# A change to a kernel

A Trainium2 kernel in raw Bass. Each change is traced through the code before it is run; then its result is given, and at the end why.

## The inputs

From the reference program:

~~~python
kernel_name = 'mk_adaln_attn_ffn_d1_seqx_r8_8c3dda'
~~~

The reference program's inputs, by name, type and shape:

~~~text
x: float32 [8, 256, 128]
cond_8: float32 [8, 8]
L0_cond_skill_gate: float32 [8, 128, 512]
L0_cond_skill_up: float32 [8, 128, 512]
L0_cond_skill_down: float32 [8, 512, 128]
L0_cond_shared_gate: float32 [128, 512]
L0_cond_shared_up: float32 [128, 512]
L0_cond_shared_down: float32 [512, 128]
L0_attn_Wq: float32 [128, 128]
L0_attn_bq: float32 [128]
L0_attn_Wdown: float32 [128, 32]
L0_attn_bdown: float32 [32]
L0_attn_Wup: float32 [32, 256]
L0_attn_bup: float32 [256]
L0_attn_Wout: float32 [128, 128]
L0_attn_bout: float32 [128]
L0_cond2_W_base: float32 [128, 128]
L0_cond2_b_base: float32 [128]
L0_cond2_As: float32 [8, 16, 128]
L0_cond2_Bs: float32 [8, 128, 16]
L0_ffn_switch_w: float32 [128, 8]
L0_ffn_switch_b: float32 [8]
L0_ffn_w1: float32 [8, 128, 512]
L0_ffn_b1: float32 [8, 512]
L0_ffn_w2: float32 [8, 512, 128]
L0_ffn_b2: float32 [8, 128]
~~~

## The kernel

This version passes the check below. Parts that the changes do not touch are left out, as marked.

~~~python
from contextlib import ExitStack
import concourse.bass as bass
from concourse import mybir
F32 = mybir.dt.float32
F32R = mybir.dt.float32r
BF16 = mybir.dt.bfloat16
U32 = mybir.dt.uint32
I32 = mybir.dt.int32
ACT = mybir.ActivationFunctionType
ALU = mybir.AluOpType
AX = mybir.AxisListType.X
B, S, D = 8, 256, 128
T = B * S
E, F = 8, 512
NH, DH = 16, 8
LAT = 32
TOP_K, MOE_LAYERS = 2, 12
FC = F // 128
TT = T // 128
SLOT_TILES = TT + E - 1
SLOTS = SLOT_TILES * 128
PROB, IDX, ROW = 2 * D, 2 * D + 1, 2 * D + 2
NO_TOKEN = 1 << 20
RING = 6
LEAD = SLOT_TILES % RING
HOT_W = F + FC + D
FFN_W = HOT_W + F
FIELDS = [("switch_b", E), ("cond_rows", B), ("wq", D), ("wq_swap", D), ("wk", D), ("wk_swap", D), ("wv", D),
          ("wdown", LAT), ("bdown", 1), ("wout", D), ("bout", 1), ("wbase", D),
          ("bbase", 1), ("lora_a", D), ("lora_b", D), ("switch_w", E), ("cos", 4 * D), ("sin", 4 * D), ("ident", D),
          ("earlier_row", D), ("falling", E), ("ramp", TT), ("before", E * E), ("slot_tile", SLOT_TILES)]
AT, CONST_W = {}, 0
# ... lines 33 to 35 left out
def adaln_program(nc, x_t, cond, experts, ffn, consts, query_bias, token_ids, out):
    ctx = ExitStack()
    with ctx:
        first = ctx.enter_context(ExitStack())
        def sb(name, shape, dt=F32, at=ctx):
            return at.enter_context(nc.sbuf_tensor(name, shape, dt))
        def sem(name):
            return ctx.enter_context(nc.semaphore(name))
        gu_bank = [ctx.enter_context(nc.psum_tensor(f"gu_bank{i}", [128, 2, 512], F32)) for i in (0, 1)]
        y_bank, x0, x1, x2 = [ctx.enter_context(nc.psum_tensor(n, [128, 512], F32)) for n in ("y_bank", "x0", "x1", "x2")]
        slot_dram = nc.dram_tensor("slot_dram", [SLOTS, ROW], F32).ap()
# ... lines 47 to 49 left out
        fw = sb("fw", [128, 3 * 7 * F])[:, 0:E * FFN_W].rearrange("p (e w) -> p e w", e=E)
# ... lines 51 to 53 left out
        xt = sb("xt", [128, T])
        def const(name, rows=128):
            a, w = AT[name]
            return c[0:rows, a:a + w]
# ... lines 58 to 67 left out
        xt_hi = sb("xt_hi", [128, T], F32R)
        xt_lo = sb("xt_lo", [128, T], F32R)
# ... lines 70 to 82 left out
        qk_prod = sb("qk_prod", [128, 2, NH, NH, DH])
# ... lines 84 to 114 left out
        slot = sb("slot", [128, TT], U32)
        ended = sb("ended", [128, SLOT_TILES, E])
        owner_f = sb("owner_f", [128, SLOT_TILES])
        owner = sb("owner", [128, SLOT_TILES], U32)
        empty = sb("empty", [128, ROW])
        srow = [pv_prod[:].rearrange("p a b c d -> p (a b c d)")[:, i * ROW:(i + 1) * ROW] for i in range(RING)]
        hot = [qk_prod[:].rearrange("p a b c d -> p (a b c d)")[:, i * HOT_W:(i + 1) * HOT_W] for i in range(RING)]
        st = [hid[:, 2, i * 128:(i + 1) * 128] for i in (0, 1)]
        fh = [gelu[:, i, :].rearrange("p (k s) -> p k s", k=FC) for i in (0, 1)]
        y1 = [hid[:, i, 0:D] for i in (0, 1)]
        z = [hid[:, i, D:2 * D] for i in (0, 1)]
        cond_in, x_in, const_in, ids_in = sem("cond_in"), sem("x_in"), sem("const_in"), sem("ids_in")
        gu_in = [sem(f"gu_in{k}") for k in range(3)]
        down_in = [sem(f"down_in{k}") for k in range(3)]
        empty_out = sem("empty_out")
        rt, r_expd, chosen_done, weight_done = sem("rt"), sem("r_expd"), sem("chosen_done"), sem("weight_done")
        x_hi_done, x_lo_done = sem("x_hi_done"), sem("x_lo_done")
        gu_hi_done = [sem(f"gu_hi_done{k}") for k in range(3)]
        gu_lo_done = [sem(f"gu_lo_done{k}") for k in range(3)]
        slot_used = [sem(f"slot_used{k}") for k in range(3)]
        gu_mm, gelu_done, hid_done, down_mm = (
            sem(n) for n in ("gu_mm", "gelu_done", "hid_done", "down_mm"))
        lora_done, eff_mm, eff_done, w_now_done = sem("lora_done"), sem("eff_mm"), sem("eff_done"), sem("w_now_done")
        ones_set, bias_in, bias_done, bias_placed = sem("ones_set"), sem("bias_in"), sem("bias_done"), sem("bias_placed")
# ... lines 139 to 146 left out
        row_in, stored = ([sem(f"{n}{i}") for i in range(RING)] for n in ("row_in", "stored"))
        def wait(eng, semaphore, value):
            if not (isinstance(value, int) and value <= 0):
                eng.wait_ge(semaphore, value)
        def at(i, o):
            return RING * i + o
        def fills(i, o):
            return 16 * (i + o // RING) + 16
        def tiles(eng, lead, end, body):
            for t in range(lead):
                body(0, t)
            with eng.Fori(0, (end - lead) // RING) as i:
                for j in range(RING):
                    body(i, lead + j)
        def pipeline(eng, step):
            for n in range(3):
                step(n)
            with eng.Fori(3, B) as n:
                step(n)
            for n in range(B, B + 3):
                step(n)
        def has(n, lag):
            return not isinstance(n, int) or 0 <= n - lag < B
        UNITS = [(k, half) for k in (2, 0, 1) for half in (0, 1)]
        NU = len(UNITS)
        def used_by(b, k):
            return (b - 1) * NU + UNITS.index((k, 1)) + 1 if not (isinstance(b, int) and b == 0) else 0
        g_bank = [gu_bank[i][:, 0, :] for i in (0, 1)]
        u_bank = [gu_bank[i][:, 1, :] for i in (0, 1)]
        h_bank, st_bank, fy_bank = g_bank, [x0, x1], [x2, y_bank]
        block = ctx.enter_context(nc.Block())
        @block.sync
        def _(sp):
            sp.dma_start(cb[:].rearrange("p b e -> p (b e)"), cond).then_inc(cond_in, 16)
            sp.dma_start(xt[:], x_t).then_inc(x_in, 16)
            sp.dma_start(gu[2][:], experts[E, :, 0:2 * F]).then_inc(gu_in[2], 16)
            sp.dma_start(down[2][:], experts[E, :, 2 * F:3 * F]).then_inc(down_in[2], 16)
            sp.wait_ge(chosen_done, 1)
            def expert_load(b, k):
                e = sp.value_load(chosen[0:1, b, k:k + 1] if isinstance(b, int) else
                                  chosen[:].rearrange("p b e -> p (b e)")[0:1, bass.ds(b * 8 + k, 1)],
                                  min_val=0, max_val=E - 1)
                src = experts[bass.ds(e, 1)].rearrange("a p f -> p (a f)")
                wait(sp, gu_hi_done[k], b)
                wait(sp, gu_lo_done[k], b)
                sp.dma_start(gu[k][:], src[:, 0:2 * F]).then_inc(gu_in[k], 16)
                wait(sp, slot_used[k], b)
                sp.dma_start(down[k][:], src[:, 2 * F:3 * F]).then_inc(down_in[k], 16)
            expert_load(0, 0)
            sp.dma_start(c[:], consts).then_inc(const_in, 16)
            sp.dma_start(bias_in_f[:], query_bias).then_inc(bias_in, 16)
            sp.dma_start(ids[:], token_ids).then_inc(ids_in, 16)
            expert_load(0, 1)
            sp.wait_ge(bias_done, 3)
            for i in range(3):
                sp.dma_start(bias_rows[i:i + 1, :], bias_split[:, i, :]).then_inc(bias_placed, 16)
            with sp.Fori(1, B) as b:
                expert_load(b, 0)
                expert_load(b, 1)
            sp.wait_ge(slot_used[1], B)
            for e in range(E):
                sp.dma_start(fw[:, e, :], ffn[e]).then_inc(ffn_in, 16)
            sp.wait_ge(scattered, 16 * TT)
            def ffn_load(i, o):
                q = o % RING
                wait(sp, stored[q], fills(i, o - RING))
                sp.dma_start(srow[q], slot_dram[bass.ds(at(i, o) * 128, 128), :]).then_inc(row_in[q], 16)
            tiles(sp, LEAD + RING, SLOT_TILES, ffn_load)
            for t in range(SLOT_TILES - RING, SLOT_TILES):
                sp.wait_ge(stored[t % RING], fills(0, t))
        @block.gpsimd
        def _(pool):
            nc.gpsimd.memset(ones_b[:], 1.0).then_inc(ones_set, 1)
            nc.gpsimd.memset(lat[:], 1.0).then_inc(ones_set, 1)
            nc.gpsimd.memset(empty[:], 0.0).then_inc(ones_set, 1)
            pool.wait_ge(ones_set, 3)
            nc.gpsimd.memset(empty[:, IDX:IDX + 1].bitcast(I32), NO_TOKEN).then_inc(ones_set, 1)
            pool.wait_ge(ones_set, 4)
            for i in range(SLOT_TILES):
                pool.dma_start(slot_dram[i * 128:(i + 1) * 128, :], empty[:]).then_inc(empty_out, 16)
            def low(b, k):
                pool.wait_ge(gu_in[k], 16 * b + 16)
                pool.wait_ge(gu_hi_done[k], b + 1)
                wait(pool, gu_mm, used_by(b, k))
                nc.gpsimd.tensor_tensor(gu_lo[k][:], gu[k][:], gu_hi[k][:].bitcast(F32), ALU.subtract)\
                    .then_inc(gu_lo_done[k], 1)
            low(0, 2)
            def step(n):
                if has(n, 0):
                    low(n, 0)
                for tile in (0, 1):
                    if has(n, 2):
                        pool.wait_ge(s["v_read"], n - 1)
                        wait(pool, s["pv_done"], 2 * (n - 2) + tile - 1 if tile else 2 * (n - 2))
                        pool.wait_ge(s["exp_done"], n - 1)
                        nc.gpsimd.tensor_tensor(pv_prod[:, tile], prob[:, tile].unsqueeze(2).broadcast_to([128, NH, DH, NH]),
                                                v[:, tile].unsqueeze(1).broadcast_to([128, NH, DH, NH]), ALU.mult)\
                            .then_inc(s["pv_prod_done"], 1)
                    if tile == 0 and has(n, 0):
                        low(n, 1)
            pipeline(pool, step)
            pool.wait_ge(empty_out, 16 * SLOT_TILES)
            pool.wait_ge(s["row_read"], B)
            pool.wait_ge(rr_cols, 2)
            pool.wait_ge(rr_slot, 1)
            for i in range(TT):
                pool.indirect_dma_start(slot_dram, bass.IndirectOffsetOnAxis(slot[:, i:i + 1], 0),
                                        rows[:, i, :], None).then_inc(scattered, 16)
            def store(q):
                pool.indirect_dma_start(out, bass.IndirectOffsetOnAxis(srow[q][:, IDX:IDX + 1].bitcast(U32), 0),
                                        srow[q][:, D:2 * D], None, bounds_check=T - 1, oob_is_err=False)\
                    .then_inc(stored[q], 16)
            def add_x1(i, o):
                t, q = at(i, o), o % RING
                wait(pool, yo_done, t)
                pool.wait_ge(z_done, t + 1)
                nc.gpsimd.tensor_tensor(srow[q][:, D:2 * D], z[q % 2], srow[q][:, D:2 * D], ALU.add).then_inc(yo_done, 1)
                if not (isinstance(t, int) and t == 0):
                    store((q - 1) % RING)
            tiles(pool, LEAD, SLOT_TILES, add_x1)
            pool.wait_ge(yo_done, SLOT_TILES)
            store((SLOT_TILES - 1) % RING)
            for t in range(SLOT_TILES - RING, SLOT_TILES):
                pool.wait_ge(stored[t % RING], fills(0, t))
        @block.scalar
        def _(act):
            act.wait_ge(rt, 2)
            nc.scalar.activation(r_exp[:], r_exp[:], ACT.Exp).then_inc(r_expd, 1)
            def high(b, k):
                act.wait_ge(gu_in[k], 16 * b + 16)
                wait(act, gu_mm, used_by(b, k))
                nc.scalar.activation(gu_hi[k][:], gu[k][:], ACT.Copy).then_inc(gu_hi_done[k], 1)
            def unit(b, n):
                act.wait_ge(gu_mm, b * NU + n + 1)
                wait(act, hid_done, b * NU + n - 1)
                nc.scalar.activation(gelu[:, n % 2, :], g_bank[n % 2], ACT.Gelu_apprx_tanh).then_inc(gelu_done, 1)
            high(0, 2)
            act.wait_ge(const_in, 16)
            act.wait_ge(ones_set, 4)
            def step(n):
                if has(n, 0):
                    high(n, 0)
                    unit(n, 0)
                    high(n, 1)
                if has(n, 3):
                    wait(act, s["q_mm"], min(n - 1, B) if isinstance(n, int) else n - 1)
                    act.wait_ge(s["t_mm"], n - 2)
                    nc.scalar.activation(t_t[:], x0[:, 0:S], ACT.Identity, bias=const("bbase")).then_inc(s["t_read"], 1)
                if has(n, 0):
                    unit(n, 1)
                if has(n, 1):
                    wait(act, s["q_mm"], n - 1)
                    act.wait_ge(slot_used[1], n)
                    nc.scalar.activation(y[:], y_bank[:, 0:S], ACT.Copy).then_inc(s["y_read"], 1)
                if has(n, 3):
                    act.wait_ge(s["row_mm"], n - 2)
                    dst = rows[:].rearrange("p t r -> p (t r)")[:, bass.ds((n - 3) * 2 * ROW, 2 * ROW)]
                    nc.scalar.activation(dst.rearrange("p (t r) -> p t r", t=2)[:, :, 0:2 * D],
                                         x1[:].rearrange("p (t r) -> p t r", t=2), ACT.Copy).then_inc(s["row_read"], 1)
                if has(n, 0):
                    unit(n, 2)
                if has(n, 1):
                    wait(act, s["v_mm"], n - 1)
                    act.wait_ge(s["lat_mm"], n)
                    nc.scalar.activation(lat[0:LAT, :], x2[0:LAT, 0:S], ACT.Identity, bias=const("bdown", LAT))\
                        .then_inc(s["lat_read"], 1)
                if has(n, 0):
                    unit(n, 3)
                if has(n, 2):
                    act.wait_ge(s["tokt_mm"], n - 1)
                    wait(act, s["x1_mm"], n - 2)
                    nc.scalar.activation(mixed_t[:], x0[:, 0:S], ACT.Copy).then_inc(s["tokt_read"], 1)
                if has(n, 0):
                    unit(n, 4)
                if has(n, 1):
                    wait(act, s["pv_prod_done"], 2 * (n - 1))
                    act.wait_ge(s["v_mm"], n)
                    nc.scalar.activation(v[:].rearrange("p t d g -> p t g d"),
                                         x2[:, 0:2 * D].rearrange("p (t g d) -> p t g d", t=2, d=DH),
                                         ACT.Copy).then_inc(s["v_read"], 1)
                if has(n, 0):
                    unit(n, 5)
                if has(n, 1):
                    act.wait_ge(s["sub_done"], n)
                    nc.scalar.activation(prob[:], score[:], ACT.Exp, scale=float(DH) ** -0.5).then_inc(s["exp_done"], 1)
# ... lines 332 to 334 left out
            def ffn_gelu(i, o):
                t, q, par = at(i, o), o % RING, o % 2
                act.wait_ge(hot_done, t + 1)
                wait(act, fy_mm, t - 1)
                act.wait_ge(h_mm, t + 1)
                for k in range(FC):
                    ins = nc.scalar.activation(fh[par][:, k, :], h_bank[par][:, k * 128:(k + 1) * 128],
                                               ACT.Gelu_apprx_tanh, bias=hot[q][:, F + k:F + k + 1])
                ins.then_inc(h_done, 1)
            tiles(act, LEAD, SLOT_TILES, ffn_gelu)
        @block.tensor
        def _(pe):
            def gate_up(b, n):
                k, half = UNITS[n]
                if half == 0:
                    turn = b if k < 2 else 0
                    pe.wait_ge(gu_hi_done[k], turn + 1)
                    pe.wait_ge(gu_lo_done[k], turn + 1)
                wait(pe, hid_done, b * NU + n - 1)
                cols = bass.ds(b * S, S)
                for dst, base in ((g_bank[n % 2], 0), (u_bank[n % 2], F)):
                    for j in (0, 1):
                        a = base + (2 * half + j) * 128
                        o = dst[:, j * S:(j + 1) * S]
                        pe.matmul(o, gu_hi[k][:, a:a + 128], xt_hi[:, cols], start=True, stop=False)
                        pe.matmul(o, gu_hi[k][:, a:a + 128], xt_lo[:, cols], start=False, stop=False)
                        last = pe.matmul(o, gu_lo[k][:, a:a + 128], xt_hi[:, cols], start=False, stop=True)
                last.then_inc(gu_mm, 1)
            def down_proj(b, n):
                k, half = UNITS[n]
                pe.wait_ge(hid_done, b * NU + n + 1)
                if half == 0:
                    turn = b if k < 2 else 0
                    pe.wait_ge(down_in[k], 16 * (turn + 1))
                if n == 0:
                    wait(pe, s["y_read"], b)
                for j in (0, 1):
                    ch = 2 * half + j
                    last = pe.matmul(y_bank[:, 0:S], down[k][:, ch * 128:(ch + 1) * 128], hid[:, n % 3, j * S:(j + 1) * S],
                                     start=(n == 0 and j == 0), stop=(n == NU - 1 and j == 1))
                last.then_inc(slot_used[k] if half else down_mm, 1)
            pe.wait_ge(x_hi_done, 1)
            pe.wait_ge(x_lo_done, 1)
            def effective_weights():
                pe.wait_ge(const_in, 16)
                pe.wait_ge(lora_done, B)
                for j, to in ((0, x0), (1, x1)):
                    pe.matmul(to[:], const("lora_a"), lora_scaled[:, 4 * j:4 * j + 4, :], start=True, stop=True)\
                        .then_inc(eff_mm, 1)
                pe.wait_ge(eff_done, 2)
                pe.wait_ge(ones_set, 4)
                pe.wait_ge(bias_placed, 48)
            def step(n):
                if has(n, 0):
                    gate_up(n, 0)
                if has(n, 1):
                    down_proj(n - 1, NU - 2)
                if has(n, 3):
                    pe.wait_ge(s["tokt_read"], n - 2)
                    pe.wait_ge(w_now_done, n - 2)
                    pe.wait_ge(s["x1_made"], n - 2)
                    pe.matmul(x0[:, 0:S], w_now[:], x1_t[:], start=True, stop=True).then_inc(s["t_mm"], 1)
# ... lines 397 to 400 left out
                if has(n, 3):
                    pe.wait_ge(s["t_read"], n - 2)
                    for j in (0, 1):
                        pe.transpose(x1[:, j * 2 * D:j * 2 * D + D], t_t[:, j * 128:(j + 1) * 128], const("ident"))
                        last = pe.transpose(x1[:, j * 2 * D + D:j * 2 * D + 2 * D], x1_t[:, j * 128:(j + 1) * 128], const("ident"))
                    last.then_inc(s["row_mm"], 1)
                    for j in (0, 1):
                        last = pe.matmul(x0[:, j * E:(j + 1) * E], t_t[:, j * 128:(j + 1) * 128], const("switch_w"),
                                         start=True, stop=True)
                    last.then_inc(s["logit_mm"], 1)
                if has(n, 0):
                    gate_up(n, 2)
                    if isinstance(n, int) and n == 0:
                        effective_weights()
                    down_proj(n, 0)
                if has(n, 1):
                    pe.wait_ge(s["y_read"], n)
                    wait(pe, s["v_read"], n - 1)
                    pe.matmul(x2[0:LAT, 0:S], const("wdown"), y[:], start=True, stop=True).then_inc(s["lat_mm"], 1)
                    wait(pe, s["rope_read"], 2 * (n - 1))
                    if has(n, 3):
                        pe.wait_ge(s["row_read"], n - 2)
                        pe.wait_ge(s["logit_read"], n - 2)
                    for i, (to, w) in enumerate(((x0, "wq"), (x1, "wq_swap"))):
                        pe.matmul(to[:], ones_b[0:3, :], bias_rows[:, 4 * D * i:4 * D * (i + 1)], start=True, stop=False,
                                  skip_group_check=True)
                        for j in (0, 1):
                            last = pe.matmul(to[:, j * 2 * D:j * 2 * D + D], y[:, j * 128:(j + 1) * 128], const(w),
                                             start=False, stop=False, skip_group_check=True)
                    last.then_inc(s["q_mm"], 1)
                if has(n, 0):
                    gate_up(n, 3)
                    down_proj(n, 1)
                if has(n, 1):
                    pe.wait_ge(s["lat_read"], n)
                    for to, w in ((x0, "wk"), (x1, "wk_swap")):
                        for j in (0, 1):
                            last = pe.matmul(to[:, j * 2 * D + D:j * 2 * D + 2 * D], lat[:, j * 128:(j + 1) * 128],
                                             const(w, LAT + 1), start=False, stop=True, skip_group_check=True)
                    last.then_inc(s["k_mm"], 1)
                    for j in (0, 1):
                        last = pe.matmul(x2[:, j * D:(j + 1) * D], lat[:, j * 128:(j + 1) * 128], const("wv", LAT + 1),
                                         start=True, stop=True)
                    last.then_inc(s["v_mm"], 1)
                if has(n, 0):
                    gate_up(n, 4)
                    down_proj(n, 2)
                if has(n, 2):
                    pe.wait_ge(s["rope_read"], 2 * min(n, B) if isinstance(n, int) else 2 * n)
                    if isinstance(n, int) and n > B:
                        pe.wait_ge(s["logit_read"], n - 2)
                        pe.wait_ge(s["row_read"], n - 2)
                    pe.wait_ge(s["tok_done"], n - 1)
                    for j in (0, 1):
                        last = pe.transpose(x0[:, j * 128:(j + 1) * 128], mixed_tok[:, j, :], const("ident"))
                    last.then_inc(s["tokt_mm"], 1)
                if has(n, 0):
                    gate_up(n, 5)
# ... lines 459 to 465 left out
            pe.matmul(x1[:, TT * E:2 * TT * E], ones_b[:], onehot_b[:], start=True, stop=True).then_inc(count_mm, 1)
            def slots_t(i, o):
                t, q = at(i, o), o % RING
                wait(pe, st_done, t - 1)
                pe.wait_ge(row_in[q], fills(i, o))
                pe.transpose(st_bank[q % 2][:, 0:128], srow[q][:, 0:D], const("ident")).then_inc(st_mm, 1)
            def ffn_h(i, o):
                t, q = at(i, o), o % RING
                pe.wait_ge(hot_done, t + 1)
                wait(pe, h_done, t - 1)
                pe.wait_ge(st_done, t + 1)
                for k in range(FC):
                    last = pe.matmul(h_bank[q % 2][:, k * 128:(k + 1) * 128], hot[q][:, k * 128:(k + 1) * 128], st[q % 2],
                                     start=True, stop=True)
                last.then_inc(h_mm, 1)
            def ffn_y(i, o):
                t, q = at(i, o), o % RING
                e = pe.value_load(owner[0:1, bass.ds(t, 1)], min_val=0, max_val=E - 1)
                wait(pe, y1_done, t - 1)
                pe.wait_ge(h_done, t + 1)
                w2 = fw[:, bass.ds(e, 1), HOT_W:].rearrange("p a w -> p (a w)")
                for k in range(FC):
                    last = pe.matmul(fy_bank[q % 2][:, 0:D], fh[q % 2][:, k, :], w2[:, k * D:(k + 1) * D],
                                     start=(k == 0), stop=(k == FC - 1))
                last.then_inc(fy_mm, 1)
            def ffn_tile(i, o):
                t = at(i, o)
                ffn_h(i, o)
                if not (isinstance(t, int) and t == 0):
                    ffn_y(i, o - 1)
                if not (isinstance(t, int) and t >= SLOT_TILES - 2):
                    slots_t(i, o + 2)
            pe.wait_ge(rr_owner, 1)
            pe.wait_ge(ffn_in, 16 * E)
            slots_t(0, 0)
            slots_t(0, 1)
            tiles(pe, LEAD, SLOT_TILES - RING, ffn_tile)
            for t in range(SLOT_TILES - RING, SLOT_TILES):
                ffn_tile(0, t)
            ffn_y(0, SLOT_TILES - 1)
        @block.vector
        def _(dve):
            done = [0]
            def chain(ins):
                done[0] += 1
                ins.then_inc(rt, 1)
                dve.wait_ge(rt, done[0])
            dve.wait_ge(cond_in, 16)
            chain(nc.vector.reduce_max(r_max[:], cb[:], AX))
            chain(nc.vector.tensor_tensor(r_exp[:], cb[:], r_max[:].unsqueeze(2).broadcast_to([128, B, E]), ALU.subtract))
# ... lines 516 to 527 left out
            chain(nc.vector.tensor_tensor(r_w[:], r_top[:, :, 0:TOP_K], r_norm[:].unsqueeze(2).broadcast_to([128, B, TOP_K]),
                                          ALU.mult))
            chain(nc.vector.tensor_scalar(r_part[:], r_w[:], 1.0 - 1.0 / MOE_LAYERS, None, ALU.mult))
            chain(nc.vector.scalar_tensor_tensor(weight[:, :, 0:TOP_K], r_w[:], 1.0 / MOE_LAYERS, r_part[:], ALU.mult, ALU.add))
            nc.vector.memset(weight[:, :, TOP_K:TOP_K + 1], 1.0).then_inc(weight_done, 1)
            dve.wait_ge(weight_done, 1)
            dve.wait_ge(x_in, 16)
            nc.vector.tensor_copy(xt_hi[:], xt[:]).then_inc(x_hi_done, 1)
            dve.wait_ge(x_hi_done, 1)
            nc.vector.tensor_tensor(xt_lo[:], xt[:], xt_hi[:].bitcast(F32), ALU.subtract).then_inc(x_lo_done, 1)
            weights = weight[:].rearrange("p b k -> p (b k)")
            def unit(b, n):
                k, half = UNITS[n]
                dve.wait_ge(gelu_done, b * NU + n + 1)
                if half == 0:
                    pk, turn = UNITS[(n - 3) % NU][0], (b if n >= 3 else b - 1)
                    wait(dve, slot_used[pk], turn + 1)
                else:
                    wait(dve, down_mm, b * (NU // 2) + (n - 3) // 2 + 1)
                nc.vector.scalar_tensor_tensor(hid[:, n % 3, :], u_bank[n % 2], weights[:, bass.ds(b * (TOP_K + 1) + k, 1)],
                                               gelu[:, n % 2, :], ALU.mult, ALU.mult).then_inc(hid_done, 1)
            def effective_weights():
                dve.wait_ge(const_in, 16)
                for b in range(B):
                    cond_b = const("cond_rows")[:, b:b + 1]
                    nc.vector.tensor_scalar(lora_scaled[:, b, :], const("lora_b"), cond_b, 2.0, ALU.mult, ALU.mult)\
                        .then_inc(lora_done, 1)
                dve.wait_ge(bias_in, 16)
                nc.vector.tensor_copy(bias_split[:, 0, :], bias_in_f[:]).then_inc(bias_done, 1)
                dve.wait_ge(bias_done, 1)
                chain(nc.vector.tensor_tensor(bias_rest[:], bias_in_f[:], bias_split[:, 0, :], ALU.subtract))
                nc.vector.tensor_copy(bias_split[:, 1, :], bias_rest[:]).then_inc(bias_done, 1)
                dve.wait_ge(bias_done, 2)
                nc.vector.tensor_tensor(bias_split[:, 2, :], bias_rest[:], bias_split[:, 1, :], ALU.subtract)\
                    .then_inc(bias_done, 1)
                for j, of in ((0, x0), (1, x1)):
                    dve.wait_ge(eff_mm, j + 1)
                    nc.vector.tensor_tensor(w_eff[:, 4 * j:4 * j + 4, :], of[:].rearrange("p (b o) -> p b o", b=4),
                                            const("wbase").unsqueeze(1).broadcast_to([128, 4, D]), ALU.add).then_inc(eff_done, 1)
                dve.wait_ge(eff_done, 2)
            def step(n):
                if has(n, 3):
                    pe_passed = n - 1 if not isinstance(n, int) else min(n - 1, B)
                    dve.wait_ge(s["q_mm"], pe_passed)
                    nc.vector.tensor_copy(w_now[:], w_eff[:].rearrange("p b o -> p (b o)")[:, bass.ds((n - 3) * D, D)])\
                        .then_inc(w_now_done, 1)
                    if isinstance(n, int) and n > B:
                        dve.wait_ge(s["row_mm"], n - 3)
                    dve.wait_ge(s["x1_mm"], n - 2)
                    nc.vector.scalar_tensor_tensor(x1_t[:], x1[:, 0:S], const("bout"), xt[:, bass.ds((n - 3) * S, S)],
                                                   ALU.add, ALU.add).then_inc(s["x1_made"], 1)
                if has(n, 0):
                    unit(n, 0)
                    unit(n, 1)
                    if isinstance(n, int) and n == 0:
                        effective_weights()
                if has(n, 3):
                    dve.wait_ge(s["logit_mm"], n - 2)
                    dst = logit[:].rearrange("p t e -> p (t e)")[:, bass.ds((n - 3) * 2 * E, 2 * E)]
                    nc.vector.tensor_tensor(dst.rearrange("p (t e) -> p t e", e=E),
                                            x0[:, 0:2 * E].rearrange("p (t e) -> p t e", e=E),
                                            const("switch_b").unsqueeze(1).broadcast_to([128, 2, E]), ALU.add)\
                        .then_inc(s["logit_read"], 1)
                if has(n, 2):
# ... lines 592 to 596 left out
                if has(n, 2):
# ... lines 598 to 601 left out
                    dve.wait_ge(s["pv_done"], 2 * (n - 1))
                    wait(dve, s["tokt_mm"], n - 2)
                    nc.vector.tensor_tensor(mixed_tok[:].rearrange("p t (h d) -> p t h d", d=DH), mixed[:],
                                            den[:].unsqueeze(3).broadcast_to([128, 2, NH, DH]), ALU.mult)\
# ... lines 606 to 608 left out
                if has(n, 1):
# ... lines 610 to 613 left out
                    nc.vector.tensor_tensor(qk[:].rearrange("p t j h d -> p (t j h d)"), rope[:, 0, :], rope[:, 1, :],
                                            ALU.add).then_inc(s["turned"], 1)
                    dve.wait_ge(s["turned"], n)
                    qk_product(n, 0)
                if has(n, 0):
                    unit(n, 4)
                if has(n, 1):
                    qk_product(n, 1)
                    qk_sum(n, 0)
                if has(n, 0):
                    unit(n, 5)
                if has(n, 1):
                    qk_sum(n, 1)
                    dve.wait_ge(s["score_done"], 2 * n)
                    nc.vector.reduce_max(s_max[:], score[:], AX).then_inc(s["max_done"], 1)
                    dve.wait_ge(s["max_done"], n)
                    nc.vector.tensor_tensor(score[:], score[:], s_max[:].unsqueeze(3).broadcast_to([128, 2, NH, NH]),
                                            ALU.subtract).then_inc(s["sub_done"], 1)
            def values_sum(n, tile):
                dve.wait_ge(s["pv_prod_done"], 2 * (n - 2) + tile + 1)
                nc.vector.reduce_sum(mixed[:, tile], pv_prod[:, tile], AX).then_inc(s["pv_done"], 1)
            def qk_product(n, tile):
                nc.vector.tensor_tensor(qk_prod[:, tile], qk[:, tile, 0].unsqueeze(2).broadcast_to([128, NH, NH, DH]),
                                        qk[:, tile, 1].unsqueeze(1).broadcast_to([128, NH, NH, DH]), ALU.mult)\
                    .then_inc(s["qk_prod_done"], 1)
            def qk_sum(n, tile):
                dve.wait_ge(s["qk_prod_done"], 2 * (n - 1) + tile + 1)
                if tile == 0:
                    wait(dve, s["exp_done"], n - 1)
                nc.vector.reduce_sum(score[:, tile], qk_prod[:, tile], AX).then_inc(s["score_done"], 1)
            pipeline(dve, step)
            steps = [0]
            def link(ins):
                steps[0] += 1
                ins.then_inc(rr, 1)
                dve.wait_ge(rr, steps[0])
            def over_experts(ap):
                return ap.unsqueeze(2).broadcast_to([128, TT, E])
# ... lines 652 to 662 left out
            dve.wait_ge(s["row_read"], B)
            dve.wait_ge(ids_in, 16)
            nc.vector.reciprocal(rows[:, :, PROB], l_sum[:]).then_inc(rr_cols, 1)
            nc.vector.tensor_copy(rows[:, :, IDX].bitcast(I32), ids[:]).then_inc(rr_cols, 1)
# ... lines 667 to 689 left out
                                         const("slot_tile").unsqueeze(2).broadcast_to([128, SLOT_TILES, E]), ALU.is_le))
            link(nc.vector.reduce_sum(owner_f[:], ended[:], AX))
            nc.vector.tensor_scalar(owner[:], owner_f[:], float(E - 1), None, ALU.min).then_inc(rr_owner, 1)
            def ffn_hot(i, o):
                t, q = at(i, o), o % RING
                e = dve.value_load(owner[0:1, bass.ds(t, 1)], min_val=0, max_val=E - 1)
                nc.vector.tensor_copy(hot[q], fw[:, bass.ds(e, 1), 0:HOT_W].rearrange("p a w -> p (a w)"))\
                    .then_inc(hot_done, 1)
            def ffn_st(i, o):
                t, q = at(i, o), o % RING
                wait(dve, h_mm, t - 1)
                dve.wait_ge(st_mm, t + 1)
                nc.vector.tensor_copy(st[q % 2], st_bank[q % 2][:, 0:128]).then_inc(st_done, 1)
            def ffn_y1(i, o):
                t, q = at(i, o), o % RING
                wait(dve, z_done, t - 1)
                dve.wait_ge(fy_mm, t + 1)
                nc.vector.tensor_tensor(y1[q % 2], fy_bank[q % 2][:, 0:D], hot[q][:, F + FC:], ALU.add).then_inc(y1_done, 1)
            def ffn_z(i, o):
                t, q = at(i, o), o % RING
                wait(dve, yo_done, t - 1)
                dve.wait_ge(y1_done, t + 1)
                nc.vector.tensor_scalar(z[q % 2], y1[q % 2], srow[q][:, PROB:PROB + 1], None, ALU.mult).then_inc(z_done, 1)
            def ffn_tile(i, o):
                t = at(i, o)
                if not (isinstance(t, int) and t == 0):
                    ffn_y1(i, o - 1)
                if not (isinstance(t, int) and t >= SLOT_TILES - 2):
                    ffn_st(i, o + 2)
                if not (isinstance(t, int) and t == 0):
                    ffn_z(i, o - 1)
                if not (isinstance(t, int) and t >= SLOT_TILES - 2):
                    ffn_hot(i, o + 2)
            dve.wait_ge(ffn_in, 16 * E)
            dve.wait_ge(rr_owner, 1)
            for t in (0, 1):
                ffn_hot(0, t)
                ffn_st(0, t)
            tiles(dve, LEAD, SLOT_TILES - RING, ffn_tile)
            for t in range(SLOT_TILES - RING, SLOT_TILES):
                ffn_tile(0, t)
            ffn_y1(0, SLOT_TILES - 1)
            ffn_z(0, SLOT_TILES - 1)
def kernel(**inputs):
    import numpy as np
    import concourse.bacc as bacc
    from concourse.bass_utils import run_bass_kernel_spmd
    a = {k: np.asarray(val) for k, val in inputs.items()}
    x_t = np.ascontiguousarray(a["x"].reshape(T, D).T)
    def chunked(w):
        return w.reshape(*w.shape[:-2], FC, 128, D).swapaxes(-3, -2).reshape(*w.shape[:-2], 128, FC * D)
# ... lines 741 to 753 left out
    cos = np.tile(np.cos(angle).astype(np.float32)[:, feature % half].reshape(2, 128, 1, D), (1, 1, 2, 1))
    sin = np.tile((np.sin(angle).astype(np.float32)[:, feature % half] * sign).reshape(2, 128, 1, D), (1, 1, 2, 1))
# ... lines 756 to 779 left out
    for name, (at, width) in AT.items():
# ... lines 781 to 788 left out
    args = [nc.dram_tensor(name, v.shape, mybir.dt.from_np(v.dtype), kind="ExternalInput").ap() for name, v in arrays.items()]
    out = nc.dram_tensor("out", (T, D), F32, kind="ExternalOutput").ap()
# ... lines 791 to 794 left out
~~~

## The check

Each version is built for the chip and then run in the instruction-level simulator with its race detector on. The run must end, and the outputs must be finite and agree with the reference within bounds. A version can fail by a data race, a semaphore race, a deadlock, NaN or inf, wrong values, a read of memory that it has not written, or a refusal by the build. The simulator fills memory that was never written with NaN and refuses most reads of bytes that still belong to an earlier tile. The race detector takes semaphore waits and drains, with what follows from them, as order. Queue order serves between TensorE's matmuls and transposes, except in the row-tile case below; on another engine it does not order a compute instruction's write after an earlier compute instruction's read, whatever the distance. It also counts as data races, when nothing orders them, two engines on one PSUM bank and 32-partition quadrant, reads included; two matmuls from different row tiles of one tiling mode into one bank and quadrant; and two Pool instructions in which different Q7 cores both read or both write the same 16 partitions, the cores being counted from each operand's start partition. A wait on an engine's compute instruction covers its earlier compute instructions. Most reads of SBUF or PSUM bytes last written under another tensor's name are refused, padding included.

## Change 1, to the kernel above

~~~diff
--- before.py
+++ after.py
@@ -21,7 +21,7 @@
 SLOTS = SLOT_TILES * 128
 PROB, IDX, ROW = 2 * D, 2 * D + 1, 2 * D + 2
 NO_TOKEN = 1 << 20
-RING = 6
+RING = 8
 LEAD = SLOT_TILES % RING
 HOT_W = F + FC + D
 FFN_W = HOT_W + F
@@ -118,12 +118,13 @@
         owner = sb("owner", [128, SLOT_TILES], U32)
         empty = sb("empty", [128, ROW])
         srow = [pv_prod[:].rearrange("p a b c d -> p (a b c d)")[:, i * ROW:(i + 1) * ROW] for i in range(RING)]
-        hot = [qk_prod[:].rearrange("p a b c d -> p (a b c d)")[:, i * HOT_W:(i + 1) * HOT_W] for i in range(RING)]
+        hot = [qk_prod[:].rearrange("p a b c d -> p (a b c d)")[:, i * HOT_W:(i + 1) * HOT_W] for i in range(4)]
         st = [hid[:, 2, i * 128:(i + 1) * 128] for i in (0, 1)]
         fh = [gelu[:, i, :].rearrange("p (k s) -> p k s", k=FC) for i in (0, 1)]
         y1 = [hid[:, i, 0:D] for i in (0, 1)]
         z = [hid[:, i, D:2 * D] for i in (0, 1)]
-        cond_in, x_in, const_in, ids_in = sem("cond_in"), sem("x_in"), sem("const_in"), sem("ids_in")
+        cond_in, const_in, ids_in = sem("cond_in"), sem("const_in"), sem("ids_in")
+        x_in = [sem("x_in_first"), sem("x_in_rest")]
         gu_in = [sem(f"gu_in{k}") for k in range(3)]
         down_in = [sem(f"down_in{k}") for k in range(3)]
         empty_out = sem("empty_out")
@@ -178,8 +179,8 @@
         @block.sync
         def _(sp):
             sp.dma_start(cb[:].rearrange("p b e -> p (b e)"), cond).then_inc(cond_in, 16)
-            sp.dma_start(xt[:], x_t).then_inc(x_in, 16)
             sp.dma_start(gu[2][:], experts[E, :, 0:2 * F]).then_inc(gu_in[2], 16)
+            sp.dma_start(xt[:, 0:S], x_t[:, 0:S]).then_inc(x_in[0], 16)
             sp.dma_start(down[2][:], experts[E, :, 2 * F:3 * F]).then_inc(down_in[2], 16)
             sp.wait_ge(chosen_done, 1)
             def expert_load(b, k):
@@ -193,13 +194,17 @@
                 wait(sp, slot_used[k], b)
                 sp.dma_start(down[k][:], src[:, 2 * F:3 * F]).then_inc(down_in[k], 16)
             expert_load(0, 0)
+            expert_load(0, 1)
+            sp.dma_start(xt[:, S:], x_t[:, S:]).then_inc(x_in[1], 16)
             sp.dma_start(c[:], consts).then_inc(const_in, 16)
             sp.dma_start(bias_in_f[:], query_bias).then_inc(bias_in, 16)
             sp.dma_start(ids[:], token_ids).then_inc(ids_in, 16)
-            expert_load(0, 1)
             sp.wait_ge(bias_done, 3)
             for i in range(3):
                 sp.dma_start(bias_rows[i:i + 1, :], bias_split[:, i, :]).then_inc(bias_placed, 16)
+            sp.wait_ge(ones_set, 4)
+            for i in range(SLOT_TILES):
+                sp.dma_start(slot_dram[i * 128:(i + 1) * 128, :], empty[:]).then_inc(empty_out, 16)
             with sp.Fori(1, B) as b:
                 expert_load(b, 0)
                 expert_load(b, 1)
@@ -207,11 +212,9 @@
             for e in range(E):
                 sp.dma_start(fw[:, e, :], ffn[e]).then_inc(ffn_in, 16)
             sp.wait_ge(scattered, 16 * TT)
-            def ffn_load(i, o):
-                q = o % RING
-                wait(sp, stored[q], fills(i, o - RING))
-                sp.dma_start(srow[q], slot_dram[bass.ds(at(i, o) * 128, 128), :]).then_inc(row_in[q], 16)
-            tiles(sp, LEAD + RING, SLOT_TILES, ffn_load)
+            for t in range(SLOT_TILES):
+                wait(sp, stored[t % RING], fills(0, t - RING))
+                sp.dma_start(srow[t % RING], slot_dram[t * 128:(t + 1) * 128, :]).then_inc(row_in[t % RING], 16)
             for t in range(SLOT_TILES - RING, SLOT_TILES):
                 sp.wait_ge(stored[t % RING], fills(0, t))
         @block.gpsimd
@@ -222,8 +225,6 @@
             pool.wait_ge(ones_set, 3)
             nc.gpsimd.memset(empty[:, IDX:IDX + 1].bitcast(I32), NO_TOKEN).then_inc(ones_set, 1)
             pool.wait_ge(ones_set, 4)
-            for i in range(SLOT_TILES):
-                pool.dma_start(slot_dram[i * 128:(i + 1) * 128, :], empty[:]).then_inc(empty_out, 16)
             def low(b, k):
                 pool.wait_ge(gu_in[k], 16 * b + 16)
                 pool.wait_ge(gu_hi_done[k], b + 1)
@@ -339,7 +340,7 @@
                 act.wait_ge(h_mm, t + 1)
                 for k in range(FC):
                     ins = nc.scalar.activation(fh[par][:, k, :], h_bank[par][:, k * 128:(k + 1) * 128],
-                                               ACT.Gelu_apprx_tanh, bias=hot[q][:, F + k:F + k + 1])
+                                               ACT.Gelu_apprx_tanh, bias=hot[q % 4][:, F + k:F + k + 1])
                 ins.then_inc(h_done, 1)
             tiles(act, LEAD, SLOT_TILES, ffn_gelu)
         @block.tensor
@@ -373,20 +374,20 @@
                     last = pe.matmul(y_bank[:, 0:S], down[k][:, ch * 128:(ch + 1) * 128], hid[:, n % 3, j * S:(j + 1) * S],
                                      start=(n == 0 and j == 0), stop=(n == NU - 1 and j == 1))
                 last.then_inc(slot_used[k] if half else down_mm, 1)
-            pe.wait_ge(x_hi_done, 1)
-            pe.wait_ge(x_lo_done, 1)
             def effective_weights():
                 pe.wait_ge(const_in, 16)
                 pe.wait_ge(lora_done, B)
                 for j, to in ((0, x0), (1, x1)):
                     pe.matmul(to[:], const("lora_a"), lora_scaled[:, 4 * j:4 * j + 4, :], start=True, stop=True)\
                         .then_inc(eff_mm, 1)
-                pe.wait_ge(eff_done, 2)
-                pe.wait_ge(ones_set, 4)
-                pe.wait_ge(bias_placed, 48)
             def step(n):
                 if has(n, 0):
+                    if isinstance(n, int) and n < 2:
+                        pe.wait_ge(x_hi_done, n + 1)
+                        pe.wait_ge(x_lo_done, n + 1)
                     gate_up(n, 0)
+                    if isinstance(n, int) and n == 1:
+                        effective_weights()
                 if has(n, 1):
                     down_proj(n - 1, NU - 2)
                 if has(n, 3):
@@ -410,10 +411,12 @@
                     last.then_inc(s["logit_mm"], 1)
                 if has(n, 0):
                     gate_up(n, 2)
-                    if isinstance(n, int) and n == 0:
-                        effective_weights()
                     down_proj(n, 0)
                 if has(n, 1):
+                    if isinstance(n, int) and n == 1:
+                        pe.wait_ge(eff_done, 2)
+                        pe.wait_ge(ones_set, 4)
+                        pe.wait_ge(bias_placed, 48)
                     pe.wait_ge(s["y_read"], n)
                     wait(pe, s["v_read"], n - 1)
                     pe.matmul(x2[0:LAT, 0:S], const("wdown"), y[:], start=True, stop=True).then_inc(s["lat_mm"], 1)
@@ -475,7 +478,7 @@
                 wait(pe, h_done, t - 1)
                 pe.wait_ge(st_done, t + 1)
                 for k in range(FC):
-                    last = pe.matmul(h_bank[q % 2][:, k * 128:(k + 1) * 128], hot[q][:, k * 128:(k + 1) * 128], st[q % 2],
+                    last = pe.matmul(h_bank[q % 2][:, k * 128:(k + 1) * 128], hot[q % 4][:, k * 128:(k + 1) * 128], st[q % 2],
                                      start=True, stop=True)
                 last.then_inc(h_mm, 1)
             def ffn_y(i, o):
@@ -489,19 +492,17 @@
                                      start=(k == 0), stop=(k == FC - 1))
                 last.then_inc(fy_mm, 1)
             def ffn_tile(i, o):
-                t = at(i, o)
-                ffn_h(i, o)
-                if not (isinstance(t, int) and t == 0):
-                    ffn_y(i, o - 1)
-                if not (isinstance(t, int) and t >= SLOT_TILES - 2):
-                    slots_t(i, o + 2)
+                if not (isinstance(i, int) and o < 2):
+                    ffn_h(i, o - 2)
+                if not (isinstance(i, int) and o < 3):
+                    ffn_y(i, o - 3)
+                if not (isinstance(i, int) and o >= SLOT_TILES):
+                    slots_t(i, o)
             pe.wait_ge(rr_owner, 1)
             pe.wait_ge(ffn_in, 16 * E)
-            slots_t(0, 0)
-            slots_t(0, 1)
-            tiles(pe, LEAD, SLOT_TILES - RING, ffn_tile)
-            for t in range(SLOT_TILES - RING, SLOT_TILES):
-                ffn_tile(0, t)
+            tiles(pe, LEAD, SLOT_TILES, ffn_tile)
+            ffn_tile(0, SLOT_TILES)
+            ffn_tile(0, SLOT_TILES + 1)
             ffn_y(0, SLOT_TILES - 1)
         @block.vector
         def _(dve):
@@ -531,10 +532,12 @@
             chain(nc.vector.scalar_tensor_tensor(weight[:, :, 0:TOP_K], r_w[:], 1.0 / MOE_LAYERS, r_part[:], ALU.mult, ALU.add))
             nc.vector.memset(weight[:, :, TOP_K:TOP_K + 1], 1.0).then_inc(weight_done, 1)
             dve.wait_ge(weight_done, 1)
-            dve.wait_ge(x_in, 16)
-            nc.vector.tensor_copy(xt_hi[:], xt[:]).then_inc(x_hi_done, 1)
-            dve.wait_ge(x_hi_done, 1)
-            nc.vector.tensor_tensor(xt_lo[:], xt[:], xt_hi[:].bitcast(F32), ALU.subtract).then_inc(x_lo_done, 1)
+            def split_x(i, a, end):
+                dve.wait_ge(x_in[i], 16)
+                nc.vector.tensor_copy(xt_hi[:, a:end], xt[:, a:end]).then_inc(x_hi_done, 1)
+                dve.wait_ge(x_hi_done, i + 1)
+                nc.vector.tensor_tensor(xt_lo[:, a:end], xt[:, a:end], xt_hi[:, a:end].bitcast(F32), ALU.subtract)\
+                    .then_inc(x_lo_done, 1)
             weights = weight[:].rearrange("p b k -> p (b k)")
             def unit(b, n):
                 k, half = UNITS[n]
@@ -560,11 +563,13 @@
                 dve.wait_ge(bias_done, 2)
                 nc.vector.tensor_tensor(bias_split[:, 2, :], bias_rest[:], bias_split[:, 1, :], ALU.subtract)\
                     .then_inc(bias_done, 1)
+            def effective_sum():
                 for j, of in ((0, x0), (1, x1)):
                     dve.wait_ge(eff_mm, j + 1)
                     nc.vector.tensor_tensor(w_eff[:, 4 * j:4 * j + 4, :], of[:].rearrange("p (b o) -> p b o", b=4),
                                             const("wbase").unsqueeze(1).broadcast_to([128, 4, D]), ALU.add).then_inc(eff_done, 1)
                 dve.wait_ge(eff_done, 2)
+            split_x(0, 0, S)
             def step(n):
                 if has(n, 3):
                     pe_passed = n - 1 if not isinstance(n, int) else min(n - 1, B)
@@ -579,8 +584,8 @@
                 if has(n, 0):
                     unit(n, 0)
                     unit(n, 1)
-                    if isinstance(n, int) and n == 0:
-                        effective_weights()
+                    if isinstance(n, int) and n == 1:
+                        effective_sum()
                 if has(n, 3):
                     dve.wait_ge(s["logit_mm"], n - 2)
                     dst = logit[:].rearrange("p t e -> p (t e)")[:, bass.ds((n - 3) * 2 * E, 2 * E)]
@@ -622,6 +627,9 @@
                     qk_sum(n, 0)
                 if has(n, 0):
                     unit(n, 5)
+                    if isinstance(n, int) and n == 0:
+                        split_x(1, S, T)
+                        effective_weights()
                 if has(n, 1):
                     qk_sum(n, 1)
                     dve.wait_ge(s["score_done"], 2 * n)
@@ -693,7 +701,7 @@
             def ffn_hot(i, o):
                 t, q = at(i, o), o % RING
                 e = dve.value_load(owner[0:1, bass.ds(t, 1)], min_val=0, max_val=E - 1)
-                nc.vector.tensor_copy(hot[q], fw[:, bass.ds(e, 1), 0:HOT_W].rearrange("p a w -> p (a w)"))\
+                nc.vector.tensor_copy(hot[q % 4], fw[:, bass.ds(e, 1), 0:HOT_W].rearrange("p a w -> p (a w)"))\
                     .then_inc(hot_done, 1)
             def ffn_st(i, o):
                 t, q = at(i, o), o % RING
@@ -704,32 +712,26 @@
                 t, q = at(i, o), o % RING
                 wait(dve, z_done, t - 1)
                 dve.wait_ge(fy_mm, t + 1)
-                nc.vector.tensor_tensor(y1[q % 2], fy_bank[q % 2][:, 0:D], hot[q][:, F + FC:], ALU.add).then_inc(y1_done, 1)
+                nc.vector.tensor_tensor(y1[q % 2], fy_bank[q % 2][:, 0:D], hot[q % 4][:, F + FC:], ALU.add).then_inc(y1_done, 1)
             def ffn_z(i, o):
                 t, q = at(i, o), o % RING
                 wait(dve, yo_done, t - 1)
                 dve.wait_ge(y1_done, t + 1)
                 nc.vector.tensor_scalar(z[q % 2], y1[q % 2], srow[q][:, PROB:PROB + 1], None, ALU.mult).then_inc(z_done, 1)
             def ffn_tile(i, o):
-                t = at(i, o)
-                if not (isinstance(t, int) and t == 0):
-                    ffn_y1(i, o - 1)
-                if not (isinstance(t, int) and t >= SLOT_TILES - 2):
-                    ffn_st(i, o + 2)
-                if not (isinstance(t, int) and t == 0):
-                    ffn_z(i, o - 1)
-                if not (isinstance(t, int) and t >= SLOT_TILES - 2):
-                    ffn_hot(i, o + 2)
+                if not (isinstance(i, int) and o < 3):
+                    ffn_y1(i, o - 3)
+                if not (isinstance(i, int) and o >= SLOT_TILES):
+                    ffn_st(i, o)
+                if not (isinstance(i, int) and o < 3):
+                    ffn_z(i, o - 3)
+                if not (isinstance(i, int) and o >= SLOT_TILES):
+                    ffn_hot(i, o)
             dve.wait_ge(ffn_in, 16 * E)
             dve.wait_ge(rr_owner, 1)
-            for t in (0, 1):
-                ffn_hot(0, t)
-                ffn_st(0, t)
-            tiles(dve, LEAD, SLOT_TILES - RING, ffn_tile)
-            for t in range(SLOT_TILES - RING, SLOT_TILES):
+            tiles(dve, LEAD, SLOT_TILES, ffn_tile)
+            for t in range(SLOT_TILES, SLOT_TILES + 3):
                 ffn_tile(0, t)
-            ffn_y1(0, SLOT_TILES - 1)
-            ffn_z(0, SLOT_TILES - 1)
 def kernel(**inputs):
     import numpy as np
     import concourse.bacc as bacc
~~~

### Trace

1. Hunks in order.
- `RING` 6 to 8. `SLOT_TILES` = 16+8-1 = 23, so `LEAD` goes from 5 to 7. `srow`, `row_in` and `stored` grow to 8 entries.
- `hot` becomes 4 views of `qk_prod`, indexed `q % 4`.
- `x_in` becomes two semaphores; `xt` arrives in two DMAs.
- SP: `expert_load(0, 1)` moves earlier. The 23 `slot_dram` fills move from Pool to SP. The row loads become a static loop.
- ACT: bias from `hot[q % 4]`.
- PE: x waits move into steps 0 and 1, `effective_weights` moves to step 1, and its last three waits go before the lat/q matmuls. FFN stages are re-lagged.
- DVE: `split_x`, `effective_weights` at the end of step 0, `effective_sum` in step 1, FFN lags changed to 3.

2. Views. `ROW` = 258, so 8 slots take 2064 of `pv_prod`'s 4096 floats. `HOT_W` = 644, so 4 slots take 2576 of `qk_prod`'s 4096. Slot 7 covers 1806 to 2063 and now enters tile 1 of `pv_prod`. Could a row load overwrite a live tile 1? SP waits `scattered, 16 * TT`. Pool scatters only after `rr_cols`, which DVE raises after the pipeline, where it waited `pv_done, 2 * (n - 1)`, both tiles' sums. Closed.

3. Loop arithmetic. `tiles(…, 7, 23)` runs o = 0..6, then i = 0,1 with o = 7..14, giving t = 7..14 and 15..22. Since 8i is a multiple of 8, `o % 8`, `o % 4` and `o % 2` all agree with t. `fills(1, 14)` = 16*(1+1)+16 = 48 for t = 22, the third fill of slot 6: correct. The SP wait has `fills(0, t-8)` = 0 for t<8 (skipped), 16 for t = 8..15, 32 for t = 16..22. The final waits are 32 for slot 7 (t=15) and 48 for slots 0..6, matching 2 and 3 stores.

4. PE FFN trips. o=0: slots_t(0). o=2: h(0), slots_t(2). o=3: h(1), y(0), slots_t(3). Middle i=1,o=7: h(13), y(12), slots_t(15). Tail: tile 23 gives h(21), y(20); tile 24 gives h(22), y(21); then y(22). DVE: tiles 23, 24, 25 give y1 and z of 20, 21, 22. Every tile is handled once.

5. Does the new lag deadlock? PE in trip t needs `hot_done` t-1 and `st_done` t-1 for h(t-2), produced in DVE trip t-2. y(t-3) needs gelu(t-3), which needs h(t-3) and y(t-5). DVE trip t opens with y1(t-3), needing y(t-3), which PE issues before slots_t(t). DVE st(t) needs `h_mm` t-1, that is h(t-2), also earlier in PE's trip. z(t-3) needs `yo_done` t-4, that is add(t-5), whose z came in DVE trip t-2. SP's row t needs store(t-8), issued inside add(t-7), whose z came in trip t-4. Every dependency points backwards.

6. Is four `hot` buffers enough? hot(t) overwrites t-4. In the same DVE trip y1(t-3) waited `fy_mm` t-2; y(t-3) waited `h_done` t-2, so gelu(t-4), and h(t-4) before it, are complete. The DVE read by y1(t-4) needs a semaphore, because queue order does not cover a write after a read: z(t-3) waits `y1_done` t-2, covering it. At t=4, z(1) waits 2 and y1(0) is done. The forward direction: h(t) waits `hot_done` t+1, and y1(t) follows through the fy chain.

7. `st`, `st_bank`, `fy_bank`, `h_bank`. st(t) waits `h_mm` t-1, freeing the half used by t-2. slots_t(t) waits `st_done` t-1, so DVE has read that bank. y(t) waits `y1_done` t-1, h(t) waits `h_done` t-1. Banks alternate between x0/x1, x2/y_bank and the two gate banks, and waits order each engine pair that meets on one bank. `srow[q]` reuse waits `stored[q]`; that store followed add, z, fy, h, st and thus the transpose.

8. Split input. DVE copies columns 0:256, waits `x_hi_done` 1, and subtracts; after unit(0,5) it does 256:2048 and reaches 2. PE waits 1/1 at step 0 and 2/2 at step 1, and `cols` at step 0 is 0:256, disjoint from the second write. Steps 2 and up use columns covered by the count of 2. Each part has its own DMA semaphore, avoiding the shared-count trap the Trainium skill describes in "DMA: Bandwidth & Descriptors".

9. Start-up cycle? SP waits `bias_done, 3` before `expert_load(1, …)`, and DVE now produces it after unit(0,5). That unit needs `down_mm` 2 (down_proj 0 and 2 of batch 0) and six gelus, using `gu[0..2]`, `down[2]`, `down[0]` and the first part of `xt`, whose loads SP issues before the wait. ACT's `const_in` wait is met by a DMA issued before `bias_done` too. PE gate_up(1,0) needs `x_hi_done` 2, which DVE reaches without needing step 1. Was `expert_load(0, 1)` formerly behind anything DVE needs? It is only earlier now.

10. Step 1. PE `effective_weights` needs `const_in` and `lora_done` 8, from DVE's step 0. DVE unit(1,0) needs `slot_used[0]` 1 from down_proj(0,3); its call lies among omitted PE lines near the end of step 0 that the diff leaves alone. unit(1,1) needs `down_mm` 3 from down_proj(0,4), after PE's effective matmuls, which do not wait for DVE's step 1. Then `effective_sum` finds `eff_mm` 2. gate_up(1,2) needs the second load of expert 0, which depends on `bias_done` and `ones_set`, both independent of `eff_done`. No cycle.

11. x0/x1 banks at step 1: PE writes them, DVE reads x0 after `eff_mm` 1 while PE may write x1, a separate bank. The q matmuls come after `eff_done, 2`. ACT's first x0 read is at n=2. `w_eff` is first read at n=3, after `eff_done`. `bias_rows` and `ones_b` are read after `bias_placed, 48` and `ones_set, 4`.

12. The `chain` in `effective_weights` still increments `rt` in static DVE order, so its counter matches; ACT's `rt` 2 was met long before.

13. Fills on SP: `empty` is read after `ones_set, 4`. Pool waits `empty_out` 16*23, the full total, before scattering. The fills write DRAM nobody else touches then.

14. Omitted allocations: the `first` stack may let temporaries such as `lora_scaled` or `bias_split` share bytes with later tensors. They now live into step 1. Tensors written after `q_mm` are ordered behind them, but perhaps `y`, written by ACT at step 1, would not be. Nothing printed shows such a sharing, so this stays a residual risk.

15. Weighing: the ring arithmetic, lags, start-up waits and bank uses all close. The riskiest new access is the DVE write of `hot[q % 4]`, closed by z(t-3)'s `dve.wait_ge(y1_done, t + 1)` with the `fy_mm` wait before it. The forecast is a pass, with the unseen allocations as the doubt.

Verdict before the run: it passes the check (chance of passing: 81 in 100).

### Result

The version passed the check.

## Why change 1 passed

A near version deadlocked:

~~~text
DeadlockException: Deadlock detected!
simulate(): machine quiescent with 31 timeline(s) still parked — deadlock:
  core 0 I-1014: parked on SemWait { wait: SyncWait { sync_type: semaphore, id: 129, ant_name: Some("hid_done"), wait_mode: sem_ge_imm, wait_value: Some(7), wait_reg: None }, receive_overhead_ns: 29 }
  core 0 I-2415: parked on SemWait { wait: SyncWait { sync_type: semaphore, id: 132, ant_name: Some("eff_mm"), wait_mode: sem_ge_imm, wait_value: Some(1), wait_reg: None }, receive_overhead_ns: 7 }
  core 0 I-273: parked on SemWait { wait: SyncWait { sync_type: semaphore, id: 118, ant_name: Some("gu_hi_done0"), wait_mode: sem_ge_imm, wait_val
~~~

From that version to this one:

~~~diff
--- before.py
+++ after.py
@@ -381,5 +381,4 @@
                     pe.matmul(to[:], const("lora_a"), lora_scaled[:, 4 * j:4 * j + 4, :], start=True, stop=True)\
                         .then_inc(eff_mm, 1)
-                pe.wait_ge(eff_done, 2)
             def step(n):
                 if has(n, 0):
@@ -388,4 +387,6 @@
                         pe.wait_ge(x_lo_done, n + 1)
                     gate_up(n, 0)
+                    if isinstance(n, int) and n == 1:
+                        effective_weights()
                 if has(n, 1):
                     down_proj(n - 1, NU - 2)
@@ -414,5 +415,6 @@
                 if has(n, 1):
                     if isinstance(n, int) and n == 1:
-                        effective_weights()
+                        pe.wait_ge(eff_done, 2)
+                        pe.wait_ge(ones_set, 4)
                         pe.wait_ge(bias_placed, 48)
                     pe.wait_ge(s["y_read"], n)
@@ -562,4 +564,5 @@
                 nc.vector.tensor_tensor(bias_split[:, 2, :], bias_rest[:], bias_split[:, 1, :], ALU.subtract)\
                     .then_inc(bias_done, 1)
+            def effective_sum():
                 for j, of in ((0, x0), (1, x1)):
                     dve.wait_ge(eff_mm, j + 1)
@@ -582,4 +585,6 @@
                     unit(n, 0)
                     unit(n, 1)
+                    if isinstance(n, int) and n == 1:
+                        effective_sum()
                 if has(n, 3):
                     dve.wait_ge(s["logit_mm"], n - 2)
~~~

The fragile place is the start-up handshake between TensorE and VectorE over `eff_mm`.

In the near version `effective_weights` on DVE still held the sum, so after `unit(0, 5)` DVE waited for `eff_mm` 1. PE called its `effective_weights` only in step 1, behind `gate_up(n, 2)` and `down_proj(n, 0)`. Both wait for `hid_done`: 1*6+2-1 = 7 and 1*6+0+1 = 7. The seventh increment is DVE's `unit(1, 0)`, which stood behind the `eff_mm` wait. The message shows this pair, `hid_done` at 7 and `eff_mm` at 1. That I-1014 is the `gate_up` wait is likely, since it comes first; the other parked instructions are consequences.

Now PE issues both matmuls right after `gate_up(1, 0)`, whose `hid_done` wait is 5, met in step 0. They wait only for `const_in` and `lora_done`. DVE takes the sum in `effective_sum()`, after `unit(1, 1)`, and `pe.wait_ge(eff_done, 2)` sits later, before the matmuls that overwrite x0 and x1.

The deciding rule comes from the code: each engine runs its own stream in order, so a wait must not stand ahead of the increment that its partner needs first. The run passed in the simulator; the chip was not run.

The trace in hindsight. The forecast was right. Step 10 decided it: PE's effective matmuls do not wait for DVE's step 1. Step 9 closed the `bias_done` side.

Step 11 is false in "while PE may write x1": `effective_sum` follows `unit(1, 1)`, which waits `down_mm` 3 from `down_proj(0, 4)`, issued after both matmuls, so both are complete.

Step 14 is false for `lora_scaled` in "`y`, written by ACT at step 1, would not be": ACT first waits `slot_used[1]` 1, raised by `down_proj(0, 5)`, which PE likely issues after those matmuls (its call is left out).

Steps 10 and 14 rested on left-out lines: the calls of `down_proj(0, 3)` and the allocations. The pass settles step 14's doubt for the simulator only.

To carry over. When a two-engine exchange moves to a later step of a software pipeline, compute each wait standing before both halves and check that no increment it needs is issued behind the partner's wait.
